# A change to a kernel

A Trainium2 kernel in raw Bass. Each change is traced through the code before it is run; then its result is given, and at the end why.

## The inputs

From the reference program:

~~~python
kernel_name = 'mk_gps_d1_gnn_r8_305a37'
~~~

The reference program's inputs, by name, type and shape:

~~~text
x: float32 [12500, 256]
src: int32 [200000]
dst: int32 [200000]
L0_gnn_weight: float32 [256, 256]
L0_gnn_attn_l: float32 [4, 64]
L0_gnn_attn_r: float32 [4, 64]
L0_mix_Wq: float32 [256, 256]
L0_mix_Wk: float32 [256, 256]
L0_mix_Wv: float32 [256, 256]
L0_mix_Wm: float32 [256, 256]
L0_mix_W1: float32 [512, 512]
L0_mix_W2: float32 [512, 256]
L0_mix_g1: float32 [256]
L0_mix_b1: float32 [256]
L0_mix_g2: float32 [256]
L0_mix_b2: float32 [256]
L0_ffn_sW1: float32 [256, 256]
L0_ffn_sb1: float32 [256]
L0_ffn_sW2: float32 [256, 128]
L0_ffn_sb2: float32 [128]
L0_ffn_sW3: float32 [128, 256]
L0_ffn_sb3: float32 [256]
L0_ffn_eW1: float32 [4, 256, 128]
L0_ffn_eb1: float32 [4, 128]
L0_ffn_eW2: float32 [4, 128, 64]
L0_ffn_eb2: float32 [4, 64]
L0_ffn_eW3: float32 [4, 64, 256]
L0_ffn_eb3: float32 [4, 256]
L0_ffn_gW: float32 [256, 4]
L0_ffn_gb: float32 [4]
~~~

## The kernel

This version passes the check below. Parts that the changes do not touch are left out, as marked.

~~~python
from contextlib import ExitStack
import concourse.bass as bass
from concourse import mybir
F32 = mybir.dt.float32
F32R = mybir.dt.float32r
I32 = mybir.dt.int32
ALU = mybir.AluOpType
ACT = mybir.ActivationFunctionType
AXX = mybir.AxisListType.X
N_NODES = 12500
C = 256
HEADS, HEAD_CH = 4, 64
# ... lines 13 to 17 left out
T = 4
GR = R * T
NG = -(-N_NODES // GR)
LAST_T = 2
LAST_R = (N_NODES - (NG - 1) * GR) // LAST_T
LAST_AT = (NG - 1) * GR
CK = C // P
BANK = 512
XT_W = C + HEADS
XA_W = XT_W + HEADS
# ... lines 28 to 34 stand in the diff
                              ("sW3", 1, 256), ("eW1", 8, 128), ("eW3", 2, 256)):
    W_AT[_name] = (W_TOTAL, _cols)
    W_TOTAL += _chunks * _cols
SEMAPHORES = (
    "base", "den", "den_rows", "dx", "e1_mm", "e1_relu", "e2_hi", "e2_lo", "e2_mm", "e2_relu", "e2g",
    "g_hi", "g_split", "gate_rows", "gates", "gath0", "gath1", "gb", "gnn", "gw", "h_lo", "h_mm", "h_relu", "hb_mm", "ident", "lg", "lg_mm", "lt_mm",
    "idx0", "idx1", "k_exp", "kden", "k_hi", "k_mm", "k_split", "kf", "kvT", "kv_mm", "kx", "kxT", "kxs", "kxt_mm", "mT",
    "mT_hi", "m_mm", "m_norm", "masks", "mt", "mv_m", "mv_x1", "mv_y", "mv_z", "out", "out_mm", "p1_act",
    "p1_dve", "p1_pe", "p1_pool", "q", "q_den", "q_exp", "q_min", "q_mm", "qz", "qz_hi", "rs_m", "rs_x1", "rs_y",
    "rs_z", "s1_lo", "s1_mm", "s1_relu", "s2_lo", "s2_mm", "s2_out", "s2_relu", "scaleT", "scale_t", "soft_exp", "soft_sub",
    "st0", "st1", "t", "tab0", "tab1", "tables", "top_exp", "w2", "w2_mean", "w_first", "w_hi", "w_later", "w_lo",
    "w_split1", "wk", "wk_split", "xT_free", "xl0", "xl1", "xo0", "xo1", "x0", "x1", "x1T", "x1T_hi", "x1t", "x_split", "xmid", "xn1", "xr_hi",
# ... lines 47 to 49 left out
def gps_layer(nc, A):
    ctx = ExitStack()
    with ctx:
        def sb(name, shape, dt=F32, stack=ctx):
            return stack.enter_context(nc.sbuf_tensor(name, shape, dt))
        S = {name: ctx.enter_context(nc.semaphore("s_" + name)) for name in SEMAPHORES}
# ... lines 56 to 63 left out
        def due(count):
            return not isinstance(count, int) or count > 0
# ... lines 66 to 111 left out
        LX, LM, LY, LZ = (0, 4), 1, 2, 3
# ... lines 113 to 120 left out
        row_n = sb("row_n", [R, T, C])
# ... lines 122 to 158 left out
        base = sb("base", [R, T, C])
        xmid = [sb(f"xmid{n}", [R, T, C]) for n in range(2)]
# ... lines 161 to 176 left out
        scaleT = sb("scaleT", [P, GR], F32R)
        mT_hi = sb("mT_hi", [P, CK, GR], F32R)
        mT_lo = sb("mT_lo", [P, CK, GR], F32R)
# ... lines 180 to 194 left out
        def colT(b, n=None, t=T):
            return psum[:, b, 0:t * R] if n is None else psum[:, b:b + n, 0:t * R]
# ... lines 197 to 202 left out
        def wslice(t, name, chunk, lo=0, n=None):
            at, cols = W_AT[name]
            at += chunk * cols + lo
            return t[:, at:at + (cols if n is None else n)]
# ... lines 207 to 244 left out
        def _(sp):
# ... lines 246 to 343 left out
            def phase2(i, par, a=True, c=True, more=True, next_xT=True):
                if next_xT:
                    sp.wait_ge(S["xT_free"], i)
                    load_xT(i + 1, 1 - par)
                if a and more:
                    sp.wait_ge(S[f"gath{par}"], 8 * dma16(i, par))
                    load_idx(sp, i + 2, par)
                if c:
                    if due(i - 1):
                        sp.wait_ge(S["out"], i - 1)
                    in_two(sp, out_rows[0][i - 2], flat(xmid[par]), f"st{par}")
                if a and more:
                    sp.wait_ge(S["t"], i + 1)
                    load_x(i + 2, par, "y")
                    load_rn(i + 2, par)
            sp.wait_ge(S["gath0"], 8 * dma16(0, 0))
            load_idx(sp, 2, 0)
            sp.wait_ge(S["xT_free"], 1)
# ... lines 362 to 368 left out
            steps(sp, phase2, 2, NG - 4)
            for i in range(NG - 4, NG - 2):
                phase2(i, i % 2)
            for i in range(NG - 2, NG + 1):
                phase2(i, i % 2, a=i < NG, more=False, next_xT=i + 1 < NG)
            for pair in range(2):
                cols = slice(pair * C, (pair + 1) * C)
                sp.wait_ge(S["t_out"], pair + 1)
                in_two(sp, out_rows[1][:, cols], flat(xmid[0])[:, cols], "st0", LAST_R)
# ... lines 378 to 380 left out
        def _(pe):
            def transposes(src, b, done, norm=None, before=0, t=T):
                for j in range(t):
                    if norm is not None:
                        pe.wait_ge(S[norm], before + j + 1)
                    for c in range(CK):
                        last = pe.transpose(psum[:, b + c, j * R:(j + 1) * R], src[:, j, c * P:(c + 1) * P],
                                            ident[0:R, 0:R])
                last.then_inc(S[done], 1)
# ... lines 390 to 427 left out
            def phase1(v, par, kx=True, more=True):
                p1_k(v, par)
                if more:
# ... lines 431 to 435 left out
            def hidden(name, chunk, o, b, x, n=CK, t=T):
                for c in range(n):
                    last = split_mm(pe, colT(b, t=t), (wslice(w_hi, name, chunk + c, o * P, P),
# ... lines 439 to 441 left out
            def p2_q(i, par, bank=6):
                pe.wait_ge(S[f"xl{par}"], 2 * dma16(i, par))
                for q in range(CK):
                    last = hidden("Wq", 0, q, bank + q, (xT_hi[par], xT_lo[par]), t=tiles(i))
                last.then_inc(S["q_mm"], 1)
# ... lines 447 to 453 left out
            def p2_expand(i, bank=6):
                pe.wait_ge(S["den_rows"], i + 1)
                for q in range(CK):
                    pe.matmul(colT(bank + q, t=tiles(i)), den_sel[:, q, :], rdenT[:, 0:tiles(i) * R], start=True,
# ... lines 458 to 467 left out
            def w1_part(half, o, b, x, t=T):
                for c in range(CK):
                    k = 2 * half + c
                    last = split_mm(pe, colT(b, t=t),
                                    (wslice(w_hi, "W1", k, o * P, P), wslice(w_lo, "W1", k, o * P, P)),
                                    (x[0][:, c, 0:t * R], x[1][:, c, 0:t * R]), k == 0, k == 3)
                return last
# ... lines 475 to 485 left out
            phase1(NG - 1, (NG - 1) % 2, more=False)
# ... lines 487 to 494 left out
            p2_q(0, 0, 2)
# ... lines 496 to 511 left out
            w1_part(0, 0, 4, (xT_hi[0], xT_lo[0]))
# ... lines 513 to 530 left out
                    for j in range(t):
                        last = pe.matmul(psum[j * QUAD:(j + 1) * QUAD, 1, 0:R], gate_w[:, c, :], tile(zf, c, j),
                                         start=c == 0, stop=c == CK - 1)
                last.then_inc(S["lg_mm"], 1)
            def second_experts(i, q, t=T):
                pe.wait_ge(S["e1_relu"], 4 * (i - 2) + 2 * q + 2)
                for m in range(2):
                    e = 2 * q + m
# ... lines 539 to 568 stand in the diff
                p2_logits(i)
                p2_den(i, Q_BANK)
                hidden("sW1", 0, 1, 0, zT).then_inc(S["s1_mm"], 1)
                pe.wait_ge(S["h_relu"], 4 * (i - 1) + 4)
                for e in range(EXPERTS):
                    if e == 1:
                        pe.wait_ge(S["s1_relu"], 2 * (i - 2) + 1)
                        pe.wait_ge(S["lg"], i - 1)
                        pe.transpose(psum[0:R, 5, 0:P], logitsT[:], ident[:]).then_inc(S["lt_mm"], 1)
                    hidden("eW1", 2 * e, 0, E1_BANKS[e], zT).then_inc(S["e1_mm"], 1)
# ... lines 579 to 588 left out
                pe.wait_ge(S["scaleT"], i - 1)
                pe.wait_ge(S["s2_out"], i - 1)
                for q in range(2):
                    last = pe.matmul(colT(4 + q), gate_sel[:, q, :], scaleT[:], start=True, stop=True)
# ... lines 593 to 595 left out
                w1_part(0, 0, 4, xT, tiles(i))
                w1_part(0, 1, 5, xT, tiles(i))
                pe.wait_ge(S["s2_lo"], i - 1)
                pe.wait_ge(S["e2_relu"], 2 * (i - 1))
                for j in range(T):
                    out = rowt(2, j)
                    pe.matmul(out, scaleT[:, j * R:(j + 1) * R], out_bias[:], start=True, stop=False)
# ... lines 603 to 626 left out
            def spread_gates(i, t=T):
                pe.wait_ge(S["scaleT"], i - 1)
                pe.wait_ge(S["s2_out"], i - 1)
                for q in range(2):
                    last = pe.matmul(colT(4 + q, t=t), gate_sel[:, q, :], scaleT[:, 0:t * R], start=True, stop=True)
                last.then_inc(S["gb"], 1)
            def out_shared(i, banks, lows, t=T):
                pe.wait_ge(S["t_s2"], lows)
                pe.wait_ge(S["e2_relu"], 2 * (i - 1))
                for j in range(t):
                    pe.matmul(psum[0:R, banks[j], 0:C], scaleT[:, j * R:(j + 1) * R], out_bias[:], start=True, stop=False)
# ... lines 638 to 644 left out
            def last_turn():
                i, xT_old, mT, t = NG, (xT_hi[1 - NG % 2], xT_lo[1 - NG % 2]), (mT_hi, mT_lo), LAST_T
                pe.wait_ge(S["y"], i - 1)
                transposes(row_n, 0, "mt", "m_norm", T * (i - 1), t)
                w1_part(0, 2, 6, xT_old, t)
                w1_part(0, 3, 7, xT_old, t)
                pe.wait_ge(S["mT"], i)
                for o in range(2):
                    w1_part(1, o, 4 + o, mT, t).then_inc(S["h_mm"], 1)
                transposes(row_z, 0, "zt", "z_norm", T * (i - 2))
                for o in range(2, 4):
                    w1_part(1, o, 4 + o, mT, t).then_inc(S["h_mm"], 1)
# ... lines 657 to 705 left out
            def turn0():
                p2_q(1, 1, 2)
                pe.wait_ge(S["g_split"], 1)
                p2_m(0)
                w1_part(0, 1, 5, (xT_hi[0], xT_lo[0]))
            def turn1():
                xT0, xT1, mT = (xT_hi[0], xT_lo[0]), (xT_hi[1], xT_lo[1]), (mT_hi, mT_lo)
                p2_den(1, 2)
                transposes(row_n, 0, "mt", "m_norm", 0)
                w1_part(0, 2, 6, xT0)
                w1_part(0, 3, 7, xT0).then_inc(S["xT_free"], 1)
                pe.wait_ge(S["mT"], 1)
                for o in range(2):
                    w1_part(1, o, 4 + o, mT).then_inc(S["h_mm"], 1)
                p2_expand(1, 2)
                for o in range(2, 4):
                    w1_part(1, o, 4 + o, mT).then_inc(S["h_mm"], 1)
                pe.wait_ge(S["h_relu"], 2)
                w1_part(0, 0, 4, xT1)
                w1_part(0, 1, 5, xT1)
                pe.wait_ge(S["h_relu"], 4)
                p2_m(1)
                pe.wait_ge(S["h_lo"], 2)
                for pair in range(2):
                    for j in (2 * pair, 2 * pair + 1):
                        for k in range(4):
# ... lines 732 to 742 stand in the diff
            end_turn()
        @block.scalar
        def _(act):
            def normalize(out, src, which, done, t=T):
                for j in range(t):
                    act.activation(out[:, j, :], src(j), ACT.Identity, bias=nm[which][:, j:j + 1],
                                   scale=rs[which][:, j:j + 1]).then_inc(S[done], 1)
            def p1_norm(v, par):
# ... lines 751 to 756 left out
            def p1_copyT(v, par):
# ... lines 758 to 763 left out
                act.activation(x1T_hi[par][:, :, 0:t * R], colT(0, 2, t), ACT.Copy).then_inc(S["x1T_hi"], 1)
            def phase1(v, par, more=2):
# ... lines 766 to 770 left out
                if more >= 1:
                    p1_copyT(v + 1, 1 - par)
                for pair in range(2):
# ... lines 774 to 779 left out
                    act.activation(als[par][:, to, :], psum[0:R, of, XT_W:XA_W], ACT.Copy)
                    act.activation(xts[par][:, to, :], psum[0:R, of, 0:XT_W], ACT.Copy).then_inc(S["xts"], 1)
                if more >= 2:
# ... lines 783 to 790 left out
            for v in range(NG - 3, NG):
                phase1(v, v % 2, more=NG - 1 - v)
# ... lines 793 to 802 left out
                act.activation(w_hi[:, lo:hi], w_raw[:, lo:hi], ACT.Copy).then_inc(S["w_hi"], 1)
            def p2_exp(i):
                act.wait_ge(S["q_min"], i + 1)
                n = tiles(i) * R
                act.activation(qf[:, :, 0:n], qf[:, :, 0:n], ACT.Exp).then_inc(S["q_exp"], 1)
            p2_exp(0)
            act.wait_ge(S["kxt_mm"], 1)
            act.activation(kxT[:], psum[:, 4:6, 0:C], ACT.Copy).then_inc(S["kxT"], 1)
            act.wait_ge(S["p1_pe"], 1)
            act.activation(g_hi[:], psum[:, 5, :].rearrange("p (q n) -> p q n", q=CK),
                           ACT.Copy).then_inc(S["g_hi"], 1)
            act.drain().then_inc(S["p1_act"], 1)
            def relu_split(out, hi, b, bias, count, mm, done, t=T):
                if due(count):
                    act.wait_ge(S[mm], count)
                act.activation(out[:, 0:t * R], colT(b, t=t), ACT.Relu, bias=bias)
                act.activation(hi[:, 0:t * R], colT(b, t=t), ACT.Relu, bias=bias).then_inc(S[done], 1)
            def copy_scales(i, t=T):
                act.wait_ge(S["scale_t"], i - 1)
                for j in range(t):
                    last = act.activation(scaleT[0:QUAD, j * R:(j + 1) * R], psum[j * QUAD:(j + 1) * QUAD, 5, 0:R],
                                          ACT.Copy)
                last.then_inc(S["scaleT"], 1)
            def expert(i, e, bank, t=T):
                act.wait_ge(S["e1_mm"], 4 * (i - 2) + e + 1)
                act.activation(e1[:, e, 0:t * R], colT(bank, t=t), ACT.Relu,
                               bias=e1_bias[:, e:e + 1]).then_inc(S["e1_relu"], 1)
            def soft_exp(i, a, c):
# ... lines 831 to 846 stand in the diff
                act.wait_ge(S["zT"], i - 1)
                act.activation(zf[:], colT(0, 2), ACT.Copy).then_inc(S["zf"], 1)
                act.wait_ge(S["h_lo"], 2 * (i - 1))
                for o in range(2, 4):
                    relu_split(relu[1][:, o - 2, :], h_hi[:, o, :], 4 + o, h_bias[:, o:o + 1],
                               4 * (i - 1) + o + 1, "h_mm", "h_relu")
                act.wait_ge(S["s2_lo"], i - 2)
                for o in range(2):
                    relu_split(relu[2][:, o, :], s1_hi[:, o, :], 5 if o == 0 else 0, s1_bias[:, o:o + 1],
                               2 * (i - 2) + o + 1, "s1_mm", "s1_relu")
                    if o == 0:
                        act.wait_ge(S["lg_mm"], i - 1)
                        act.activation(logitsT[:], psum[:, 1, 0:R], ACT.Copy).then_inc(S["lg"], 1)
                for e in range(EXPERTS):
                    expert(i, e, E1_BANKS[e])
                    if e == 2:
                        soft_exp(i, True, True)
                act.wait_ge(S["gates"], i - 1)
                act.activation(top_e[:], soft_e[:, 0, :, :], ACT.Exp).then_inc(S["top_exp"], 1)
                copy_scales(i)
                query_high(i)
                act.wait_ge(S["s1_lo"], i - 1)
                second_shared(i, 4)
                act.wait_ge(S["h_lo"], 2 * (i - 1) + 1)
                second_experts(i)
                message_rows(i)
            def s1_and_logits(i, t=T):
# ... lines 874 to 876 left out
                for o in range(2):
                    relu_split(relu[2][:, o, :], s1_hi[:, o, :], 5 if o == 0 else 0, s1_bias[:, o:o + 1],
                               2 * (i - 2) + o + 1, "s1_mm", "s1_relu", t)
                    if o == 0:
                        act.wait_ge(S["lg_mm"], i - 1)
                        act.activation(logitsT[:], psum[:, 1, 0:R], ACT.Copy).then_inc(S["lg"], 1)
# ... lines 883 to 885 left out
            def second_shared(i, bank=S2_BANK, t=T):
                act.wait_ge(S["s2_mm"], i - 1)
                n = t * R
                act.activation(relu[2][:, 0, 0:n], colT(bank, t=t), ACT.Relu,
                               bias=s2_bias[:, 0:1]).then_inc(S["s2_out"], 1)
                act.drain()
                act.activation(s2_hi[:, 0:n], relu[2][:, 0, 0:n], ACT.Copy).then_inc(S["s2_relu"], 1)
            def second_experts(i, t=T):
                n = t * R
                for q in range(2):
                    act.wait_ge(S["e2_mm"], 2 * (i - 2) + q + 1)
                    act.activation(relu[0][:, q, 0:n], colT(2 + q, t=t), ACT.Relu,
                                   bias=e2_bias[:, q:q + 1]).then_inc(S["e2_relu"], 1)
                for q in range(2):
                    act.wait_ge(S["e2g"], 2 * (i - 2) + q + 1)
                    act.activation(h_hi[:, q, 0:n], relu[0][:, q, 0:n], ACT.Copy).then_inc(S["e2_hi"], 1)
            def last_turn():
                i, par, t = NG, NG % 2, LAST_T
                act.wait_ge(S["mt"], i)
                act.activation(mT_hi[:, :, 0:t * R], colT(0, 2, t), ACT.Copy).then_inc(S["mT_hi"], 1)
                act.wait_ge(S["rs_z"], i - 1)
                act.wait_ge(S["zt"], i - 2)
                normalize(row_z, lambda j: xmid[par][:, j, :], LZ, "z_norm")
                act.wait_ge(S["e2_lo"], i - 2)
                for o in range(2):
                    relu_split(relu[0][:, o, :], h_hi[:, o, :], 4 + o, h_bias[:, o:o + 1],
                               4 * (i - 1) + o + 1, "h_mm", "h_relu", t)
                    if o == 0:
                        act.wait_ge(S["zt"], i - 1)
                        act.activation(z_hi[:], colT(0, 2), ACT.Copy).then_inc(S["z_hi"], 1)
                act.wait_ge(S["zT"], i - 1)
                act.activation(zf[:], colT(0, 2), ACT.Copy).then_inc(S["zf"], 1)
                act.wait_ge(S["h_lo"], 2 * (i - 1))
                for o in range(2, 4):
                    relu_split(relu[1][:, o - 2, :], h_hi[:, o, :], 4 + o, h_bias[:, o:o + 1],
                               4 * (i - 1) + o + 1, "h_mm", "h_relu", t)
                s1_and_logits(i)
                expert(i, 0, LAST_E1[0])
                soft_exp(i, False, True)
# ... lines 925 to 933 left out
            def end_turn():
# ... lines 935 to 937 left out
                normalize(row_z, lambda j: xmid[par][:, j, :], LZ, "z_norm", t)
                act.wait_ge(S["zt"], i - 1)
                act.activation(z_hi[:, :, 0:n], colT(0, 2, t), ACT.Copy).then_inc(S["z_hi"], 1)
                act.wait_ge(S["zT"], i - 1)
                act.activation(zf[:, :, 0:n], colT(0, 2, t), ACT.Copy).then_inc(S["zf"], 1)
                s1_and_logits(i, t)
                expert(i, 0, 1, t)
                soft_exp(i, False, True)
# ... lines 946 to 954 left out
            def query_high(i):
                for q in range(CK):
                    act.wait_ge(S["q_den"], 2 * i + q + 1)
                    n = tiles(i) * R
                    act.activation(z_hi[:, q, 0:n], qf[:, q, 0:n], ACT.Copy).then_inc(S["qz_hi"], 1)
            def message_rows(i):
                act.wait_ge(S["rs_m"], i + 1)
                t = tiles(i)
                normalize(row_n, lambda j: rowt(6, j, t), LM, "m_norm", t)
            def turn0():
                query_high(0)
                p2_exp(1)
                message_rows(0)
                soft_exp(0, True, False)
            def turn1():
                act.wait_ge(S["mt"], 1)
                leave_phase1(act)
                act.activation(mT_hi[:], colT(0, 2), ACT.Copy).then_inc(S["mT_hi"], 1)
                for o in range(4):
                    relu_split(relu[o // 2][:, o % 2, :], h_hi[:, o, :], 4 + o, h_bias[:, o:o + 1], o + 1,
                               "h_mm", "h_relu")
# ... lines 976 to 986 stand in the diff
            end_turn()
        @block.vector
        def _(dve):
            tt, ts, stt = dve.tensor_tensor, dve.tensor_scalar, dve.scalar_tensor_tensor
            def stats(which, tiles, src):
                for j in tiles:
                    dve.bn_stats(bn[which % 4][:, j, :], src(j))
            def aggregate(which, done):
                dve.drain()
                for j in range(T):
                    last = dve.bn_aggr(mv[which][:, j, :], bn[which % 4][:, j, :])
                last.then_inc(S[done], 1)
            def p1_stats(v, par):
# ... lines 1000 to 1004 left out
                stats(LX[par], range(tiles(v)), lambda j: xb[par][:, j, :])
                aggregate(LX[par], "mv_x1")
            def p1_lowT(v, par):
# ... lines 1008 to 1010 left out
                tt(x1T_lo[par][:, :, now], colT(0, 2, t), x1T_hi[par][:, :, now], ALU.subtract).then_inc(S["x1T"], 1)
            def phase1(v, par, more=2):
# ... lines 1013 to 1019 left out
                if more >= 2:
# ... lines 1021 to 1026 left out
                if more >= 1:
# ... lines 1028 to 1034 left out
            tt(wk_lo[:], wk_raw[:], wk_hi[:], ALU.subtract).then_inc(S["wk_split"], 1)
# ... lines 1036 to 1048 left out
            tt(wx_lo[:], wx_raw[:], wx_hi[:], ALU.subtract).then_inc(S["w_split1"], 1)
# ... lines 1050 to 1083 left out
            def second_parts(n):
                dve.wait_ge(S["w_hi"], n + 1)
                lo, hi = plain_parts[n]
                tt(w_lo[:, lo:hi], w_raw[:, lo:hi], w_hi[:, lo:hi], ALU.subtract).then_inc(S["w_lo"], 1)
                if n == 1:
                    for k in range(4):
                        stt(wslice(w_lo, "W2", k), wslice(w_raw, "W2", k), w2_nmean[:, k:k + 1],
                            wslice(w_hi, "W2", k), ALU.add, ALU.subtract)
            def feature_low(i, bank=6):
                dve.wait_ge(S["q_mm"], i + 1)
                if due(2 * i):
                    dve.wait_ge(S["qz_hi"], 2 * i)
                t = tiles(i)
                ts(qf[:, :, 0:t * R], colT(bank, 2, t), 0.0, None, ALU.min).then_inc(S["q_min"], 1)
            def feature_high(i, bank=6):
                dve.wait_ge(S["q_exp"], i + 1)
                t = tiles(i)
                now = qf[:, :, 0:t * R]
                stt(now, colT(bank, 2, t), 0.0, now, ALU.max, ALU.add).then_inc(S["q"], 1)
            for v in range(NG - 3, NG):
                phase1(v, v % 2, more=NG - 1 - v)
                if v == NG - 3:
                    small_constants()
                else:
                    second_parts(v - (NG - 3) - 1)
            feature_low(0, 2)
            dve.wait_ge(S["w_hi"], 3)
            for c in range(CK):
                stt(wslice(w_lo, "W1", 2 + c), wslice(w_raw, "W1", 2 + c), g1_col[:, c:c + 1],
                    wslice(w_hi, "W1", 2 + c), ALU.mult, ALU.subtract)
# ... lines 1114 to 1117 left out
            feature_high(0, 2)
# ... lines 1119 to 1126 left out
            def soft_chain_in(i, par, a, c):
                if a:
                    dve.wait_ge(S[f"gath{par}"], 8 * dma16(i, par))
                    tt(soft[:, 1, :, :], ag[par][:], xg[par][:, :, C:C + HEADS], ALU.add)
                    dve.drain()
                if c:
                    dve.wait_ge(S["lt_mm"], i - 1)
                    rows = psum[0:R, 5, 0:P].rearrange("p (j n) -> p j n", j=T)
                    tt(soft[:, 0, :, :], rows[:, :, 0:EXPERTS],
                       gb_bc[:].unsqueeze(1).broadcast_to([R, T, EXPERTS]), ALU.add)
                if a:
                    stt(soft[:, 1, :, :], soft[:, 1, :, :], 0.01, soft[:, 1, :, :], ALU.mult, ALU.max)
                s, m = soft_views(soft, a, c)
                dve.drain()
                dve.reduce_max(m, s, AXX)
                dve.drain()
                tt(s, s, m.unsqueeze(3).broadcast_to(s.shape), ALU.subtract).then_inc(S["soft_sub"], 1)
# ... lines 1144 to 1146 left out
            def soft_chain_out(i, a, c):
                s, m = soft_views(soft_e, a, c)
                dve.wait_ge(S["soft_exp"], i + 1)
                dve.reduce_sum(m, s, AXX)
                dve.drain()
                dve.reciprocal(m, m)
                dve.drain()
                last = tt(s, s, m.unsqueeze(3).broadcast_to(s.shape), ALU.mult)
                if c:
                    last.then_inc(S["gates"], 1)
                dve.drain()
# ... lines 1158 to 1168 left out
            def top_weights(i):
# ... lines 1170 to 1187 left out
                tt(scale_rows[:, :, at:at + EXPERTS], top_e[:], top_hi[:], ALU.subtract).then_inc(S["gate_rows"], 1)
# ... lines 1189 to 1204 left out
            def y_stats_end(i, t=T):
                if due(2 * i):
                    dve.wait_ge(S["w2"], 2 * i)
                stats(LY, pair_of(1, t), lambda j: rowt(0, j, t))
                aggregate(LY, "mv_y")
            def residual(v, par, tiles):
                if 0 in tiles:
                    if due(4 * dma16(v, par)):
                        dve.wait_ge(S[f"y{par}"], 4 * dma16(v, par))
                for j in tiles:
                    last = stt(base[:, j, :], xb[par][:, j, :], rn2[par][:, 0, j:j + 1], b2_bc[:], ALU.mult, ALU.add)
                if T - 1 in tiles:
                    last.then_inc(S["t"], 1)
            def graph_layer(v, par):
                dve.drain()
                if due(v):
                    dve.wait_ge(S["base"], v)
                for h in range(HEADS):
                    for j in range(tiles(v)):
                        part = xg[par][:, j, h * HEAD_CH:(h + 1) * HEAD_CH]
                        al = soft_e[:, 1, j, h:h + 1]
                        if h == 0:
                            last = ts(gnn[:, j, :], part, al, rn2[par][:, 1, j:j + 1], ALU.mult, ALU.add)
                        else:
                            last = stt(gnn[:, j, :], part, al, gnn[:, j, :], ALU.mult, ALU.add)
# ... lines 1230 to 1250 stand in the diff
                    if due(i - 1):
                        dve.wait_ge(S["z_hi"], i - 1)
# ... lines 1253 to 1259 stand in the diff
                    dve.wait_ge(S["s1_relu"], 2 * (i - 1))
                    tt(s1_lo[:], relu[2][:], s1_hi[:], ALU.subtract).then_inc(S["s1_lo"], 1)
                if a:
                    one_over_den(i, Q_BANK)
                if c:
                    soft_chain_in(i, par, a, c)
                    dve.drain()
                    compare(i)
                    soft_chain_out(i, a, c)
                    top_weights(i)
                if b:
                    if due(2 * i - 1):
                        dve.wait_ge(S["w2"], 2 * i - 1)
                    if due(i - 1):
                        dve.wait_ge(S["rs_y"], i - 1)
                    stats(LY, (0, 1), lambda j: rowt(0, j))
                if b and not c:
                    y_stats_end(i)
                if a:
                    t = tiles(i)
                    now = slice(0, t * R)
                    for q in range(CK):
                        dve.wait_ge(S["dx"], 2 * i + q + 1)
                        tt(qf[:, q, now], qf[:, q, now], colT(6 + q, t=t), ALU.mult).then_inc(S["q_den"], 1)
                    for q in range(CK):
                        dve.wait_ge(S["qz_hi"], 2 * i + q + 1)
                        last = tt(z_lo[:, q, now], qf[:, q, now], z_hi[:, q, now], ALU.subtract)
                    last.then_inc(S["qz"], 1)
                if b and c:
                    y_stats_end(i)
                if c:
# ... lines 1291 to 1294 left out
                    for q in range(2):
                        tt(relu[0][:, q, :], relu[0][:, q, :], colT(4 + q), ALU.mult).then_inc(S["e2g"], 1)
                if a:
                    if due(i):
                        dve.wait_ge(S["rs_m"], i)
                    for pair in range(2):
                        dve.wait_ge(S["m_mm"], 2 * i + pair + 1)
                        stats(LM, pair_of(pair, t), lambda j: rowt(6, j, t))
                    aggregate(LM, "mv_m")
                if c:
                    for q in range(2):
                        if due(2 * (i - 2) + q + 1):
                            dve.wait_ge(S["e2_hi"], 2 * (i - 2) + q + 1)
                        last = tt(h_lo[:, q, :], relu[0][:, q, :], h_hi[:, q, :], ALU.subtract)
                    last.then_inc(S["e2_lo"], 1)
                if b:
                    if due(i):
                        dve.wait_ge(S["rs_y"], i)
                    if due(2 * dma16(i - 3, 1 - par)):
                        dve.wait_ge(S[f"st{1 - par}"], 2 * dma16(i - 3, 1 - par))
                    for j in range(T):
                        last = stt(xmid[1 - par][:, j, :], rowt(0, j), rs[LY][:, j:j + 1], g2_bc[:],
# ... lines 1317 to 1321 left out
                    tt(xmid[1 - par][:], xmid[1 - par][:], base[:], ALU.add).then_inc(S["xmid"], 1)
# ... lines 1323 to 1325 left out
                    stats(LZ, range(T), lambda j: xmid[1 - par][:, j, :])
                    aggregate(LZ, "mv_z")
                if a and not c:
                    dve.drain()
                    soft_chain_in(i, par, a, c)
                    soft_chain_out(i, a, c)
                if c:
                    if due(i - 1):
                        dve.wait_ge(S["out_mm"], i - 1)
                    tt(xmid[par][:], xmid[par][:], rows4(2), ALU.add).then_inc(S["out"], 1)
            def gated(i, t=T):
                now = slice(0, t * R)
                dve.wait_ge(S["gb"], i - 1)
                for q in range(2):
                    dve.wait_ge(S["e2_relu"], 2 * (i - 2) + q + 1)
                    tt(relu[0][:, q, now], relu[0][:, q, now], colT(4 + q, t=t), ALU.mult).then_inc(S["e2g"], 1)
                for q in range(2):
                    dve.wait_ge(S["e2_hi"], 2 * (i - 2) + q + 1)
                    last = tt(h_lo[:, q, now], relu[0][:, q, now], h_hi[:, q, now], ALU.subtract)
                last.then_inc(S["e2_lo"], 1)
            def s2_low(i, t=T):
                now = slice(0, t * R)
                dve.wait_ge(S["s2_relu"], i - 1)
                tt(s2_lo[:, now], relu[2][:, 0, now], s2_hi[:, now], ALU.subtract).then_inc(S["t_s2"], 1)
            def z_low(i, t=T):
                now = slice(0, t * R)
                dve.wait_ge(S["z_hi"], i - 1)
                tt(z_lo[:, :, now], colT(0, 2, t), z_hi[:, :, now], ALU.subtract).then_inc(S["zT"], 1)
            def last_turn():
                i, par, t = NG, NG % 2, LAST_T
                now = slice(0, t * R)
                to = xmid[1 - par]
                residual(i - 1, 1 - par, (0,))
                dve.wait_ge(S["mT_hi"], i)
                tt(mT_lo[:, :, now], colT(0, 2, t), mT_hi[:, :, now], ALU.subtract).then_inc(S["mT"], 1)
                graph_layer(i - 1, 1 - par)
                z_low(i)
                residual(i - 1, 1 - par, (1,))
# ... lines 1364 to 1366 left out
                soft_chain_in(i, par, False, True)
                dve.drain()
                compare(i)
                soft_chain_out(i, False, True)
                top_weights(i)
                dve.wait_ge(S["w2"], 2 * i - 1)
                dve.wait_ge(S["rs_y"], i - 1)
                stats(LY, pair_of(0, t), lambda j: rowt(0, j, t))
                y_stats_end(i, t)
                dve.wait_ge(S["rs_y"], i)
                dve.wait_ge(S[f"st{1 - par}"], 2 * dma16(i - 3, 1 - par))
                for j in range(t):
                    last = stt(to[:, j, :], rowt(0, j, t), rs[LY][:, j:j + 1], g2_bc[:], ALU.mult, ALU.mult)
# ... lines 1380 to 1384 left out
                stats(LZ, range(t), lambda j: to[:, j, :])
                aggregate(LZ, "mv_z")
                s2_low(i)
                gated(i)
            def end_turn():
# ... lines 1390 to 1393 left out
                for pair in range(2):
                    at, b = xmid[1 - par][:, 2 * pair:2 * pair + 2, :], LAST_OUT[2 * pair]
                    last = tt(at, at, psum[0:R, b:b + 2, 0:C], ALU.add)
                last.then_inc(S["out"], 1)
                soft_chain_in(i, par, False, True)
# ... lines 1399 to 1401 left out
                tt(s1_lo[:, :, now], relu[2][:, :, now], s1_hi[:, :, now], ALU.subtract).then_inc(S["t_s1"], 1)
                soft_chain_out(i, False, True)
# ... lines 1404 to 1406 left out
                for j in range(t):
                    at = xmid[par][:, j, :]
                    dve.wait_ge(S["out_mm"], i - 2 + j + 1)
                    tt(at, at, psum[0:R, END_OUT[j], 0:C], ALU.add).then_inc(S["t_out"], 1)
            def over_den(i, bank):
                for q in range(CK):
                    dve.wait_ge(S["dx"], 2 * i + q + 1)
                    tt(qf[:, q, :], qf[:, q, :], colT(bank + q), ALU.mult).then_inc(S["q_den"], 1)
            def query_low(i):
                for q in range(CK):
                    dve.wait_ge(S["qz_hi"], 2 * i + q + 1)
                    last = tt(z_lo[:, q, :], qf[:, q, :], z_hi[:, q, :], ALU.subtract)
                last.then_inc(S["qz"], 1)
            def message_stats(i):
                if due(i):
                    dve.wait_ge(S["rs_m"], i)
                for pair in range(2):
                    dve.wait_ge(S["m_mm"], 2 * i + pair + 1)
                    stats(LM, (2 * pair, 2 * pair + 1), lambda j: rowt(6, j))
                aggregate(LM, "mv_m")
            def turn0():
# ... lines 1428 to 1433 left out
                tt(g_lo[:], psum[:, 5, :].rearrange("p (q n) -> p q n", q=CK), g_hi[:],
                   ALU.subtract).then_inc(S["g_split"], 1)
                query_low(0)
                dve.drain()
                feature_low(1, 2)
                message_stats(0)
                feature_high(1, 2)
                dve.drain().then_inc(S["p1_dve"], 1)
                soft_chain_in(0, 0, True, False)
            def turn1():
                one_over_den(1, 2)
                leave_phase1(dve)
# ... lines 1446 to 1478 stand in the diff
            end_turn()
        @block.gpsimd
        def _(pool):
            ptt, pts = pool.tensor_tensor, pool.tensor_scalar
            def rstd(which, mvs, count, done, plus_one=None):
                if due(count):
                    pool.wait_ge(S[mvs], count)
                ptt(veps[which][:], mv[which][:, :, 1], eps[:], ALU.add)
                pts(nmean[which][:], mv[which][:, :, 0], -1.0, None, ALU.mult)
                pool.drain()
                ptt(rs[which][:], veps[which][:], neg_half[:], ALU.pow)
                pool.drain()
                if plus_one is not None:
                    pts(plus_one, rs[which][:], 1.0, None, ALU.add)
                ptt(nm[which][:], nmean[which][:], rs[which][:], ALU.mult).then_inc(S[done], 1)
# ... lines 1494 to 1499 left out
            rstd(LX[0], "mv_x1", 1, "rs_x1", plus_one=rn1[0][:, 0, :])
# ... lines 1501 to 1508 left out
            def p1_rstd(v, par):
# ... lines 1510 to 1513 left out
                rstd(LX[par], "mv_x1", v + 1, "rs_x1", plus_one=rn1[par][:, 0, :])
            def phase1(v, par, more=True):
# ... lines 1516 to 1518 left out
                ptt(xr_lo[par][:, :, 0:C], xn1[par][:], xr_hi[par][:, :, 0:C], ALU.subtract).then_inc(S["x_split"], 1)
                if more:
                    p1_rstd(v + 2, par)
                pool.wait_ge(S["k_hi"], v + 1)
                ptt(k_lo[par][:], kf[par][:], k_hi[par][:], ALU.subtract).then_inc(S["k_split"], 1)
# ... lines 1524 to 1536 left out
            for v in range(NG - 3, NG):
                phase1(v, v % 2, more=v + 2 < NG)
            pool.drain().then_inc(S["p1_pool"], 1)
            def gathers(par, tiles):
                for j in tiles:
                    pool.indirect_dma_start(xg[par][:, j, :], None, table_xt.ap(), bass.IndirectOffsetOnAxis(
                        idx[par][:, 1, j:j + 1], 0)).then_inc(S[f"gath{par}"], 16)
                    pool.indirect_dma_start(ag[par][:, j, :], None, table_al.ap(), bass.IndirectOffsetOnAxis(
                        idx[par][:, 0, j:j + 1], 0)).then_inc(S[f"gath{par}"], 16)
            def low(out, src, hi, done):
                ptt(out, src, hi, ALU.subtract).then_inc(S[done], 1)
            def phase2(i, par, a=True, b=True, c=True, more=True, seam=False):
                ahead = a and more and b
                if a:
                    gathers(par, (2, 3))
                if b:
                    for n in range(2):
                        if due(4 * (i - 1) + 2 * n + 2):
                            pool.wait_ge(S["h_relu"], 4 * (i - 1) + 2 * n + 2)
                        low(h_lo[:, 2 * n:2 * n + 2, :], relu[n][:], h_hi[:, 2 * n:2 * n + 2, :], "h_lo")
                if c and not seam:
                    if due(2 * (i - 1)):
                        pool.wait_ge(S["s1_relu"], 2 * (i - 1))
                    low(s1_lo[:], relu[2][:], s1_hi[:], "s1_lo")
                if b:
                    if due(i):
                        pool.wait_ge(S["t"], i)
                    if due(i):
                        pool.wait_ge(S["gnn"], i)
                    if ahead:
                        pool.wait_ge(S[f"idx{1 - par}"], 2 * dma16(i + 1, 1 - par))
                    if not seam:
                        bv = base[:].rearrange("p j (h d) -> p j h d", h=HEADS)
                        ptt(bv, bv, gnn[:].unsqueeze(2).broadcast_to([R, T, HEADS, HEAD_CH]),
                            ALU.add).then_inc(S["base"], 1)
                    if ahead:
                        gathers(1 - par, (0, 1))
                if c:
                    if due(i - 1):
                        pool.wait_ge(S["s2_relu"], i - 1)
                    low(s2_lo[:], relu[2][:, 0, :], s2_hi[:], "s2_lo")
                if b:
                    if due(i - 1):
                        pool.wait_ge(S["y"], i - 1)
                    rstd(LY, "mv_y", i, "rs_y")
                if a:
                    if due(T * i):
                        pool.wait_ge(S["m_norm"], T * i)
                    rstd(LM, "mv_m", i + 1, "rs_m")
                if b:
                    if due(T * (i - 1)):
                        pool.wait_ge(S["z_norm"], T * (i - 1))
                    rstd(LZ, "mv_z", i, "rs_z")
            def last_turn():
# ... lines 1591 to 1597 left out
                rstd(LY, "mv_y", i, "rs_y")
                pool.wait_ge(S["z_norm"], T * (i - 1))
                rstd(LZ, "mv_z", i, "rs_z")
            def turn0():
                pool.wait_ge(S["tables"], 1)
                pool.wait_ge(S["idx0"], 2 * dma16(0, 0))
                gathers(0, range(T))
                pool.wait_ge(S["idx1"], 2 * dma16(1, 1))
                gathers(1, (0, 1))
                rstd(LM, "mv_m", 1, "rs_m")
                gathers(1, (2, 3))
            def turn1():
                for n in range(2):
                    pool.wait_ge(S["h_relu"], 2 * n + 2)
# ... lines 1612 to 1623 stand in the diff
            steps(pool, phase2, 3, NG - 1)
            phase2(NG - 1, (NG - 1) % 2, more=False)
            last_turn()
_INS = ["x", "src", "dst", "L0_gnn_weight", "L0_gnn_attn_l", "L0_gnn_attn_r", "L0_mix_Wq", "L0_mix_Wk", "L0_mix_Wv",
        "L0_mix_Wm", "L0_mix_W1", "L0_mix_W2", "L0_mix_g1", "L0_mix_b1", "L0_mix_g2", "L0_mix_b2", "L0_ffn_sW1",
        "L0_ffn_sb1", "L0_ffn_sW2", "L0_ffn_sb2", "L0_ffn_sW3", "L0_ffn_sb3", "L0_ffn_eW1", "L0_ffn_eb1",
        "L0_ffn_eW2", "L0_ffn_eb2", "L0_ffn_eW3", "L0_ffn_eb3", "L0_ffn_gW", "L0_ffn_gb"]
def kernel(**inputs):
# ... lines 1632 to 1644 left out
~~~

## The check

Each version is built for the chip and then run in the instruction-level simulator with its race detector on. The run must end, and the outputs must be finite and agree with the reference within bounds. A version can fail by a data race, a semaphore race, a deadlock, NaN or inf, wrong values, a read of memory that it has not written, or a refusal by the build. The simulator fills memory that was never written with NaN and refuses most reads of bytes that still belong to an earlier tile.

## Change 1, to the kernel above

~~~diff
--- before.py
+++ after.py
@@ -28,7 +28,7 @@
 KX_W = C + 2
 QUAD = 32
 PARTS = (0, 8, 16)
-E1_BANKS, Q_BANK = (4, 6, 7, 1), 2
+E1_BANKS, Q_BANK, MT2_BANK = (4, 6, 7, 1), 2, 2
 LAST_E1, LAST_OUT, END_OUT, S2_BANK = (6, 2, 3, 4), (6, 7, 2, 3), (0, 1, 6, 7), 7
 W_AT, W_TOTAL = {}, 0
 for _name, _chunks, _cols in (("Wq", 2, 256), ("W1", 4, 512), ("W2", 4, 256), ("sW1", 2, 256), ("sW2", 2, 128),
@@ -539,30 +539,25 @@
                     last = pe.matmul(psum[m * HEAD_CH:(m + 1) * HEAD_CH, 2 + q, 0:t * R], second_w[:, e, :],
                                      e1[:, e, 0:t * R], start=True, stop=True)
                 last.then_inc(S["e2_mm"], 1)
-            def phase2(i, par, own_q=True, x_ahead=False):
+            def phase2(i, par, second=False):
                 xT, mT, zT = (xT_hi[par], xT_lo[par]), (mT_hi, mT_lo), (z_hi, z_lo)
                 xT_old = (xT_hi[1 - par], xT_lo[1 - par])
-                def hidden_of_old_x():
-                    if x_ahead:
-                        pe.wait_ge(S["m_norm"], T * i)
-                    w1_part(0, 2, 6, xT_old)
-                    w1_part(0, 3, 7, xT_old).then_inc(S["xT_free"], 1)
-                if x_ahead:
-                    hidden_of_old_x()
-                pe.wait_ge(S["y"], i - 1)
-                transposes(row_n, 0, "mt", "m_norm", T * (i - 1))
-                if not x_ahead:
-                    hidden_of_old_x()
-                if own_q:
+                if not second:
+                    pe.wait_ge(S["y"], i - 1)
+                transposes(row_n, MT2_BANK if second else 0, "mt", "m_norm", T * (i - 1))
+                w1_part(0, 2, 6, xT_old)
+                w1_part(0, 3, 7, xT_old).then_inc(S["xT_free"], 1)
+                if second:
+                    pe.wait_ge(S["mT"], i)
+                else:
                     pe.wait_ge(S["out"], i - 2)
-                    p2_q(i, par, Q_BANK)
+                p2_q(i, par, Q_BANK)
                 pe.wait_ge(S["mT"], i)
-                for o in range(4 if x_ahead else 2):
+                for o in range(2):
                     w1_part(1, o, 4 + o, mT).then_inc(S["h_mm"], 1)
                 transposes(row_z, 0, "zt", "z_norm", T * (i - 2))
-                if not x_ahead:
-                    for o in range(2, 4):
-                        w1_part(1, o, 4 + o, mT).then_inc(S["h_mm"], 1)
+                for o in range(2, 4):
+                    w1_part(1, o, 4 + o, mT).then_inc(S["h_mm"], 1)
                 pe.wait_ge(S["zT"], i - 1)
                 pe.wait_ge(S["h_relu"], 4 * (i - 1) + 2)
                 hidden("sW1", 0, 0, 5, zT).then_inc(S["s1_mm"], 1)
@@ -732,11 +727,9 @@
                             last = split_mm(pe, rowt(0, j), (tile(h_hi, k, j), tile(h_lo, k, j)),
                                             (wslice(w_hi, "W2", k), wslice(w_lo, "W2", k)), k == 0, k == 3)
                     last.then_inc(S["w2"], 1)
-                pe.wait_ge(S["q_den"], 4)
-                p2_q(2, 0, 2)
             turn0()
             turn1()
-            phase2(2, 0, own_q=False, x_ahead=True)
+            phase2(2, 0, second=True)
             steps(pe, phase2, 3, NG - 1)
             phase2(NG - 1, (NG - 1) % 2)
             last_turn()
@@ -831,16 +824,17 @@
                 act.wait_ge(S["soft_sub"], i + 1)
                 part = slice(0 if c else 1, 2 if a else 1)
                 act.activation(soft_e[:, part, :, :], soft[:, part, :, :], ACT.Exp).then_inc(S["soft_exp"], 1)
-            def phase2(i, par, own_q=True):
+            def phase2(i, par, second=False):
                 act.wait_ge(S["mt"], i)
-                act.activation(mT_hi[:], colT(0, 2), ACT.Copy).then_inc(S["mT_hi"], 1)
+                act.activation(mT_hi[:], colT(MT2_BANK if second else 0, 2), ACT.Copy).then_inc(S["mT_hi"], 1)
+                if second:
+                    soft_exp(1, True, False)
                 act.wait_ge(S["rs_z"], i - 1)
                 act.wait_ge(S["zt"], i - 2)
                 normalize(row_z, lambda j: xmid[par][:, j, :], LZ, "z_norm")
                 act.wait_ge(S["e2_lo"], i - 2)
                 relu_split(relu[0][:, 0, :], h_hi[:, 0, :], 4, h_bias[:, 0:1], 4 * (i - 1) + 1, "h_mm", "h_relu")
-                if own_q:
-                    p2_exp(i)
+                p2_exp(i)
                 act.wait_ge(S["zt"], i - 1)
                 act.activation(z_hi[:], colT(0, 2), ACT.Copy).then_inc(S["z_hi"], 1)
                 relu_split(relu[0][:, 1, :], h_hi[:, 1, :], 5, h_bias[:, 1:2], 4 * (i - 1) + 2, "h_mm", "h_relu")
@@ -976,11 +970,9 @@
                     if o == 1:
                         query_high(1)
                 message_rows(1)
-                soft_exp(1, True, False)
-                p2_exp(2)
             turn0()
             turn1()
-            phase2(2, 0, own_q=False)
+            phase2(2, 0, second=True)
             steps(act, phase2, 3, NG - 1)
             phase2(NG - 1, (NG - 1) % 2)
             last_turn()
@@ -1230,21 +1222,15 @@
                     if h == HEADS - 1:
                         last.then_inc(S["gnn"], 1)
                     dve.drain()
-            def phase2(i, par, a=True, b=True, c=True, more=True, q_at=None):
-                if b and q_at is None:
+            def phase2(i, par, a=True, b=True, c=True, more=True, second=False):
+                if b:
                     residual(i - 1, 1 - par, (0,))
+                if b and not second:
+                    dve.wait_ge(S["mT_hi"], i)
+                    tt(mT_lo[:], colT(0, 2), mT_hi[:], ALU.subtract).then_inc(S["mT"], 1)
                 if b:
-                    if due(i):
-                        dve.wait_ge(S["mT_hi"], i)
-                    tt(mT_lo[:], colT(0, 2), mT_hi[:], ALU.subtract).then_inc(S["mT"], 1)
-                    if q_at is not None:
-                        dve.drain()
-                        stats(LZ, range(T), lambda j: xmid[par][:, j, :])
-                        aggregate(LZ, "mv_z")
-                        feature_high(i, q_at)
-                        residual(i - 1, 1 - par, (0,))
                     graph_layer(i - 1, 1 - par)
-                if a and q_at is None:
+                if a:
                     feature_low(i, Q_BANK)
                     feature_high(i, Q_BANK)
                 if c:
@@ -1253,7 +1239,7 @@
                     tt(z_lo[:], colT(0, 2), z_hi[:], ALU.subtract).then_inc(S["zT"], 1)
                 if b:
                     residual(i - 1, 1 - par, (1, 2, 3))
-                if q_at is not None:
+                if second:
                     dve.drain()
                     bv = base[:].rearrange("p j (h d) -> p j h d", h=HEADS)
                     tt(bv, bv, gnn[:].unsqueeze(2).broadcast_to([R, T, HEADS, HEAD_CH]), ALU.add).then_inc(S["base"], 1)
@@ -1446,33 +1432,38 @@
                 dve.wait_ge(S["mT_hi"], 1)
                 tt(mT_lo[:], colT(0, 2), mT_hi[:], ALU.subtract).then_inc(S["mT"], 1)
                 soft_chain_out(0, True, False)
-                second_parts(2)
+                graph_layer(0, 0)
                 over_den(1, 2)
                 query_low(1)
-                graph_layer(0, 0)
+                second_parts(2)
                 message_stats(1)
                 residual(0, 0, range(T))
                 dve.wait_ge(S["w2"], 1)
                 stats(LY, (0, 1), lambda j: rowt(0, j))
-                soft_chain_in(1, 1, True, False)
-                y_stats_end(1)
+                dve.drain()
                 bv = base[:].rearrange("p j (h d) -> p j h d", h=HEADS)
                 tt(bv, bv, gnn[:].unsqueeze(2).broadcast_to([R, T, HEADS, HEAD_CH]), ALU.add).then_inc(S["base"], 1)
-                soft_chain_out(1, True, False)
-                feature_low(2, 2)
-                dve.memset(scaleT[:].bitcast(F32), 0.0)
+                y_stats_end(1)
+                dve.wait_ge(S["mT_hi"], 2)
+                tt(mT_lo[:], colT(MT2_BANK, 2), mT_hi[:], ALU.subtract).then_inc(S["mT"], 1)
                 dve.wait_ge(S["rs_y"], 1)
                 for j in range(T):
                     last = stt(xmid[0][:, j, :], rowt(0, j), rs[LY][:, j:j + 1], g2_bc[:], ALU.mult, ALU.mult)
                 last.then_inc(S["y"], 1)
                 dve.drain()
                 tt(xmid[0][:], xmid[0][:], base[:], ALU.add).then_inc(S["xmid"], 1)
+                dve.drain()
+                stats(LZ, range(T), lambda j: xmid[0][:, j, :])
+                aggregate(LZ, "mv_z")
+                soft_chain_in(1, 1, True, False)
+                dve.memset(scaleT[:].bitcast(F32), 0.0)
+                soft_chain_out(1, True, False)
             one_over_den(0)
             turn0()
             turn1()
             dve.wait_ge(S["masks"], 1)
             dve.wait_ge(S["gw"], 16)
-            phase2(2, 0, q_at=2)
+            phase2(2, 0, second=True)
             steps(dve, phase2, 3, NG - 1)
             phase2(NG - 1, (NG - 1) % 2, more=False)
             last_turn()
@@ -1612,12 +1603,12 @@
                     low(h_lo[:, 2 * n:2 * n + 2, :], relu[n][:], h_hi[:, 2 * n:2 * n + 2, :], "h_lo")
                 pool.wait_ge(S["m_norm"], T)
                 rstd(LM, "mv_m", 2, "rs_m")
-                rstd(LY, "mv_y", 1, "rs_y")
                 pool.wait_ge(S["gnn"], 1)
                 pool.wait_ge(S["idx0"], 2 * dma16(2, 0))
                 gathers(0, (0,))
+                rstd(LY, "mv_y", 1, "rs_y")
+                gathers(0, (1,))
                 rstd(LZ, "mv_z", 1, "rs_z")
-                gathers(0, (1,))
             turn0()
             turn1()
             phase2(2, 0, seam=True)
~~~

### Trace

1. The diff, in order.
 - Constants: adds `MT2_BANK = 2`.
 - PE `phase2`: for `second` the message transposes go to banks 2-3 and the `y` wait is gone; `mT` is waited on before `p2_q(i, par, Q_BANK)`; the W1 order becomes the common one.
 - PE `turn1`: loses `wait q_den 4` and `p2_q(2, 0, 2)`.
 - ACT `phase2`: reads `colT(2, 2)` for `second`, then `soft_exp(1)`; `p2_exp` always runs. Both leave ACT `turn1`.
 - DVE `phase2`: for `second` skips the `mT_lo` step; the `mv_z` statistics and `q_at` path go.
 - DVE `turn1`: `graph_layer(0, 0)` first, `second_parts(2)` later, the second `mT`, `mv_z`, and `soft_chain_in/out(1)` last.
 - Pool `turn1`: gather 0 before `rstd(LY)`, gather 1 before `rstd(LZ)`.

2. Semaphore totals. `mT`: DVE `turn1` increments twice (1, 2) and `phase2(2)` not at all; `phase2(3)` gives 3. `mT_hi`: ACT gives 1 in `turn1`, 2 in `phase2(2)`; DVE waits 1 and 2. `mv_z`: one in `turn1`, matching pool `rstd(LZ, "mv_z", 1, ...)`; the next comes at the end of DVE `phase2(2)`. `q_mm`: 1, 2, then 3 from `p2_q(2, 0, Q_BANK)`; `feature_low(2)` waits 3. `q_exp` and `soft_exp` keep one increment per index `i`, and the latter reaches 2 for `soft_chain_out(1)`. All match.

3. Are banks 2-3 free when PE transposes message 2 into them? Earlier tenants are q of group 1, `p2_den(1, 2)` and `p2_expand(1, 2)`. The last reader is DVE `over_den(1, 2)`. The first transpose waits `m_norm` 5. That comes from ACT `message_rows(1)`, after `rs_m` 2, after pool's wait on `mv_m` 2, which DVE issues in `message_stats(1)`, after `over_den`. The chain closes it.

4. Banks 0-1 hold the Y rows of group 1 (`rowt(0, j)`), and the `y` wait is removed. The next PE write there is `transposes(row_z, 0, ...)`. Its first transpose waits `z_norm` 1; ACT gives that after `rs_z` 1, pool after `mv_z` 1, and DVE issues `mv_z` after the four `stt` that read `rowt(0, j)`. Nothing on PE between writes banks 0-1: W1 uses 6, 7, 4, 5 and q uses 2, 3.

5. Banks 6-7: `w1_part(0, 2, 6, xT_old)` overwrites the message rows. The old explicit `m_norm` 8 wait is gone, but the fourth transpose waits `before + j + 1` = 8 just ahead. DVE statistics finished before `rs_m` 2. Group 1's relu readers are covered by `h_relu` 4 in PE `turn1`.

6. Does `p2_q(2)` overwrite banks 2-3 while they are read? PE waits `mT` 2. DVE increments it on the subtract that reads `colT(MT2_BANK, 2)`, after `mT_hi` 2, which is ACT's copy. Both readers are done, so no bank is shared at once. The Trainium skill's PSUM page states that two engines on one bank and quadrant collide even for reads; ACT and DVE are ordered by `mT_hi`.

7. Buffers `mT_hi`/`mT_lo`: group 1's matmuls read them in PE `turn1`. ACT rewrites after `mt` 2, DVE after `mT_hi` 2. The skill's TensorE page has matmuls completing in program order, so `mt` 2 covers them.

8. Deadlock around DVE's wait for `mT_hi` 2. ACT needs `mt` 2; PE needs `h_lo` 2, the W2 matmuls and `m_norm` 8. ACT's `message_rows(1)` needs `rs_m` 2; pool needs `h_relu` 4, `m_norm` 4, `mv_m` 2. None needs DVE work after this point. `soft_exp(1)` now follows ACT's `mT_hi` copy, so it cannot block that copy.

9. Then DVE waits `rs_y` 1. Pool first waits `gnn` 1 (from `graph_layer(0, 0)`, earlier in DVE) and `idx0` for group 2. SP issues that load after `gath0` of group 0, satisfied in pool `turn0`. `mv_y` 1 precedes. DVE issues `mv_z` 1, then `soft_sub` 2, and ACT answers `soft_exp` 2 before waiting `rs_z` 1. No cycle.

10. In `phase2(2)`: DVE waits `base` 1 (given in `turn1`), then `q_mm` 3. PE needs `mT` 2 and `xl0` of group 2. The part of SP that loads it is left out; before the change DVE already needed `q_mm` 3 ahead of `t` 2, so no new demand on SP arises. ACT reaches `p2_exp(2)` after `h_mm` 5, which PE issues without further DVE help. PE `zT` 1 follows `feature_high(2)` and `z_hi` 1, which ACT issues after `p2_exp`. It progresses.

11. `qf` reuse: `feature_low(2)` waits `qz_hi` 4, which `query_high(1)` gives; `query_low(1)` is DVE's own and earlier, with drains between. PE readers of group 1's `qf` for the denominator precede `dx` 3. Closed.

12. Does moving `graph_layer(0, 0)` lose cover? It jumps ahead of waits on `w_hi` 3, `dx` and `qz_hi`. Its operands are `xg[0]`, `soft_e`, `rn2[0]`, `gnn`. `gath0` was waited for in `soft_chain_in(0)`, and `soft_chain_out` ends in a drain. The arrival of `rn2[0]` is on a semaphore that none of the jumped waits concerns; what covers it is in left-out lines. Pool's gather into `xg[0]` still waits `gnn` 1.

13. Does `second_parts(2)` arrive too late? It formerly preceded the `qz` increment, which may have ordered it for PE. Part 2 cannot hold corrected W2: `n == 1` corrects W2 low parts, and a later plain subtract would destroy them. Wq and W1 chunks 0-1 are used before `turn0`; chunks 2-3 get their own `stt`. The remaining weights start at `hidden("sW1", ...)`, after `zT` 1, which DVE issues later. The table `plain_parts` is left out, but these uses leave part 2 only the late weights.

14. Same-engine hazards on DVE. `residual` writes `base`; `stats` then `dve.drain()` precede the `gnn` addition. The `stt` into `xmid[0]`, drain, add, drain, `stats`; `aggregate` drains too. `residual(1, 1, (0,))` rewrites `base[:, 0, :]` after the drains that follow the add's read of it. The `scaleT` memset precedes the gate rows that lead to `scale_t`, hence ACT's copies. `soft_e`: ACT rewrites it after `soft_sub` 2, later than `graph_layer(0, 0)`.

15. `z_hi`/`z_lo` for z of group 1: ACT writes after `zt` 1, and PE's `p2_m(1)` is earlier. ACT's overwrite of `relu[0]` and `h_hi` follows `mt` 2, hence the W2 matmuls and pool's `h_lo` 2. Pool's `h_lo` rewrite waits `h_relu` 6, later still.

16. Middle turn 3 and the last, `NG - 1`: with `second=False` the code matches the former default path on PE, ACT and DVE, including waits on `y` and `out`. PSUM operands stay on PE, ACT and DVE; no new shape arises.

17. Forecast: no fault found. The riskiest access is `p2_q` over the relocated transposes in banks 2-3, closed by `pe.wait_ge(S["mT"], i)`. The residual doubt lies in left-out SP lines and `plain_parts`. A pass is expected.

Verdict before the run: it passes the check (chance of passing: 88 in 100).

### Result

The version passed the check. It also gave the right result on a Trainium2 chip.

## Why change 1 passed

A near version failed with a data race:

~~~text
RaceCondition: Single-core race (core 0)
READ(base) without proper synchronization with prior op WRITE(base) which is DVE instruction #437, but this READ is only synchronized with DVE instructions through #432.
Prior Instruction I-4479 : DVE TensorScalarPtr wait:S[s_y0]>=64 out=[dt.float32@base_set:[[1024, 128], [1, 256]]] in=[dt.float32@xb0_set:[[1024, 128], [1, 256]], dt.float32@rn2_0_set:[[8, 128], [1, 1]], dt.float32@b2_bc_set:[[256, 128], [1, 256]]] op0=AluOpType.mult reverse0=False op1=AluOpType.add reverse1=False apply_transpose=False is_tensor_scalar_addr=False is_scalar_tensor_tensor=True is_tensor_tensor_scan=False negate_second_output=False 
[cut]
~~~

From that version to this one:

~~~diff
--- before.py
+++ after.py
@@ -1441,4 +1441,5 @@
                 dve.wait_ge(S["w2"], 1)
                 stats(LY, (0, 1), lambda j: rowt(0, j))
+                dve.drain()
                 bv = base[:].rearrange("p j (h d) -> p j h d", h=HEADS)
                 tt(bv, bv, gnn[:].unsqueeze(2).broadcast_to([R, T, HEADS, HEAD_CH]), ALU.add).then_inc(S["base"], 1)
~~~

The easiest place to break is the hand-over of `base` inside DVE `turn1`. `residual(0, 0, range(T))` writes it, and the new order reads it soon after in `tt(bv, bv, gnn[:]...)`. Between them stand only a wait on `w2`, two `bn_stats` and the added `dve.drain()`. That drain keeps the read ordered.

The near version lacks exactly this line. Its message names READ(base) against DVE #437, whose `wait:S[s_y0]>=64`, 256 columns, and inputs `xb0`, `rn2_0` and `b2_bc` fit the first `stt` of `residual(0, 0, ...)`. The reader is likely the `base` addition. It was synchronized only through #432, probably the drain within `message_stats(1)`'s `aggregate`.

The kernel before needed no such line: `soft_chain_in(1, 1, True, False)` and `y_stats_end(1)` stood between the two, and both drain. The change moves them behind the addition.

The rule comes from the message: program order on DVE does not order a write with a later read in the checker. The Trainium skill's VectorE page also says that the pipeline flush does not make a same-engine read-after-write safe. It adds that one intervening DVE op removed the stale read in its measurements. Two such ops stand here, so harm on a chip from the near version is doubtful and not run.

The relocated transposes in banks 2-3 are kept apart from `p2_q` by `pe.wait_ge(S["mT"], i)`.

The trace in hindsight. The forecast was right. Step 14 decided it: it names the write by `residual`, the `stats`, and the `dve.drain()` before the addition. The final step ranked banks 2-3 as riskiest; that access is closed too, but the near version broke at `base`.

Step 4 is false in "Banks 0-1 hold the Y rows of group 1": they are group 0's, counted by `mv_y` 1. Step 15 is false in "z of group 1": it is group 0's. Step 5 makes the same slip in "Group 1's relu readers", and step 7 in "group 1's matmuls read them in PE `turn1`": both are group 0's, whose `h_relu` count ends at 4. None of these alters an ordering.

Step 12 left the arrival of `rn2[0]` to left-out lines, step 10 left the SP load there, and step 13 inferred the content of `plain_parts`. The pass settles these doubts for the checker, and the chip result was right as well.

To carry over. When a reordering on DVE moves a block out from between a write and a read of the same buffer, list the drains and waits inside that block and check that a drain, or a wait that proves the write complete, still stands between the two, as `dve.drain()` does here for `base`.
